# A change to a kernel

A Trainium2 kernel in raw Bass. Each change is traced through the code before it is run; then its result is given, and at the end why.

## The inputs

From the reference program:

~~~python
kernel_name = 'mk_gnn_ffn_d1_gnn_r8_0ffe34'
~~~

The reference program's inputs, by name, type and shape:

~~~text
x: float32 [6250, 256]
src: int32 [100000]
dst: int32 [100000]
L0_gnn_W: float32 [256, 256]
L0_gnn_att_src: float32 [8, 32]
L0_gnn_att_dst: float32 [8, 32]
L0_gnn_bias: float32 [256]
L0_gnn_ln_scale: float32 [256]
L0_gnn_ln_bias: float32 [256]
L0_ffn_W_gat: float32 [256, 16]
L0_ffn_att_src: float32 [4, 4]
L0_ffn_att_dst: float32 [4, 4]
L0_ffn_b_gat: float32 [16]
L0_ffn_ln_gamma: float32 [16]
L0_ffn_ln_beta: float32 [16]
L0_ffn_W1: float32 [4, 256, 512]
L0_ffn_b1: float32 [4, 512]
L0_ffn_W2: float32 [4, 512, 256]
L0_ffn_b2: float32 [4, 256]
L0_ffn_edge_index: int32 [2, 131072]
~~~

## The kernel

This version passes the check below. Parts that the changes do not touch are left out, as marked.

~~~python
import concourse.bass as bass
from concourse import mybir
from contextlib import ExitStack
N = 6250
T = 49
NP = T * 128
D = 256
BLK = 128
CH = 4
NSL = 4
CG = 8
HB = 512
HW = 576
SPREAD = 16.0
PRE2 = 24
# ... lines 16 to 26 left out
def build(nc, x_d, src_d, dst_d, W_d, as_d, ad_d, bias_d, lns_d, lnb_d, Wg_d, gas_d, gad_d, bg_d, gam_d, bet_d,
          W1_d, b1_d, W2_d, b2_d, ei_d, out_d):
    f32, i32, u32, i16, u16, f16, b16 = (mybir.dt.float32, mybir.dt.int32, mybir.dt.uint32, mybir.dt.int16, mybir.dt.uint16,
# ... lines 30 to 32 left out
    X = mybir.AxisListType.X
    ctx = ExitStack()
    with ctx:
        def sb(name, shape, dt=f32):
            return ctx.enter_context(nc.sbuf_tensor(name, shape, dt))
# ... lines 38 to 41 left out
        def sems(names):
            return [sem(n) for n in names.split()]
        flags = sb("flags", [1, 16], i32)
        g1, g2 = Graph(), Graph()
        g1.n, g1.E, g1.J, g1.H, g1.C = 1, 100000, 782, 8, 32
        g2.n, g2.E, g2.J, g2.H, g2.C = 2, 131072, 1024, 4, 4
        for q in (g1, g2):
# ... lines 49 to 53 left out
            q.K = -(-q.NCH // BLK)
            q.table = nc.dram_tensor(f"table{q.n}", (NP, q.R), f32).ap()
            q.asrc = nc.dram_tensor(f"asrc{q.n}", (NP, q.H), f32).ap()
            q.tm_d = nc.dram_tensor(f"tm{q.n}", (2 * q.K * 128,), i16).ap()
# ... lines 58 to 64 stand in the diff
        J1, K1, NC1 = g1.J, g1.K, g1.NCH
        J2, K2, NC2, W2 = g2.J, g2.K, g2.NCH, g2.W
        NG1 = NC1 // CG
        SECT = list(range(52, NC2 // W2, 2)) + [NC2 // W2]
        NSEC = len(SECT) - 1
        idx1f = sb("idx1", [128, 1664])
        g1.idx = idx1f[:, 0:NC1].bitcast(u32)
        g2.idx = sb("idx2", [128, NC2], u32)
# ... lines 73 to 79 stand in the diff
        acc1 = big[:, :].rearrange("p (t r) -> p t r", r=g1.R)
        acc2f = sb("acc2", [128, (T + 1) * g2.AR])
        acc2 = acc2f[:, :].rearrange("p (t r) -> p t r", r=g2.AR)
# ... lines 83 to 95 left out
        b2B = sb("b2B", [128, 4, D])
        b1c = sb("b1c", [128, 4, 4])
        iota = sb("iota", [128, 128])
        ident = sb("ident", [128, 128])
        ident16 = sb("ident16", [128, 128], b16)
        tri = sb("tri", [128, 128])
        ones = sb("ones", [128, 128])
        pidx = sb("pidx", [128, 9])
        rmask = sb("rmask", [128, 1])
        epsc = sb("epsc", [128, 1])
        iota16 = sb("iota16", [128, NC2], f16)
# ... lines 107 to 125 left out
        Sall = sb("Sall", [128, 3072])
# ... lines 127 to 129 left out
        STb = sb("STb", [128, 1024])
# ... lines 131 to 140 left out
        ad2 = big[:, T * g1.R:T * g1.R + 128].rearrange("p (c h) -> p c h", h=8)
# ... lines 142 to 145 left out
        pbank = [pb(f"pb{i}", [128, 512]) for i in range(8)]
# ... lines 147 to 165 left out
        Z16 = x_f[:, 6656:6752].bitcast(f16)[:, 0:177]
        selq = x_f[:, 6752:6784].bitcast(f16)[:, 0:T]
        sel2 = x_f[:, 6784:6784 + T]
        tri16 = x_f[:, 6848:6912].bitcast(f16)
# ... lines 170 to 175 left out
        Av = [x_f[:, 128 * n:128 * n + 64].bitcast(f16) for n in range(NB)]
        Ad = [x_f[:, 128 * n + 64:128 * n + 128].bitcast(f16) for n in range(NB)]
        Bv = [x_f[:, 512 + 288 * n:800 + 288 * n].bitcast(b16) for n in range(NB)]
        dcd = [x_f[:, 1664 + HW * n:1664 + HW * n + HW] for n in range(6)]
        W1s = early[:, 0:2048].rearrange("p (w k f) -> p w k f", w=2, k=2)
# ... lines 181 to 196 stand in the diff
        s_c, s_v, s_stage, s_cnt, p_tot, s_pair, p_flag, s_flag, s_fold = sems(
            "s_c s_v s_stage s_cnt p_tot s_pair p_flag s_flag s_fold")
        a_rs, s_mv, s_nb, a_xn, p_tr, v_xT, a_xT, p_ft, a_hc, v_tw = sems("a_rs s_mv s_nb a_xn p_tr v_xT a_xT p_ft a_hc v_tw")
        s_pk, p_pk, s_map, p_map, s_ready, s_tab = sems("s_pk p_pk s_map p_map s_ready s_tab")
        l_fu, l_su, l_ru, l_tmu, l_tmlu, s_fu, s_pu, s_tu = sems("l_fu l_su l_ru l_tmu l_tmlu s_fu s_pu s_tu")
        l_ta, l_tg = sems("l_ta1 l_ta2"), sems("l_tg1 l_tg2")
        xs = {n: sem("x_" + n) for n in ("v", "p", "z", "m", "go_p", "end_p")}
        l_g = sems("l_g0 l_g1")
        l_d1, s_dlT, v_oT, p_tp, a_w32, p_ad, v_z, a_ex, v_msg, p_sum, v_add = sems(
            "l_d1 s_dlT v_oT p_tp a_w32 p_ad v_z a_ex v_msg p_sum v_add")
        l_dr = sems("l_dr0 l_dr1")
        s_bF, v_mk, p_mk, s_dg, p_tot2, s_tm2, s_tails, s_base, p_ps, v_pk = sems(
            "s_bF v_mk p_mk s_dg p_tot2 s_tm2 s_tails s_base p_ps v_pk")
        s_lane, v_bv, a_av, p_pl, s_idx2 = sems("s_lane v_bv a_av p_pl s_idx2")
# ... lines 211 to 221 stand in the diff
        DONE2 = SECT[0] * W2
        def sort_order():
            yield 2000, [("keys",)]
# ... lines 225 to 243 left out
        for cost, step in sort_order():
# ... lines 245 to 249 left out
        for step, t in zip(sort_steps, due):
# ... lines 251 to 254 left out
        def ffn_order():
# ... lines 256 to 266 left out
            for bi in range(len(blk)):
                turns = ([up(bi + 1)] if bi + 1 < len(blk) else []) + [down(bi)]
                while turns:
                    for one in list(turns):
                        step = next(one, None)
                        if step is None:
                            turns.remove(one)
                        else:
                            yield step
                if blk[bi][1] == 12 and blk[bi][0] + 2 < 4:
                    yield [("weights", blk[bi][0] + 2)]
        ffn_steps = list(ffn_order())
        NFILL2 = 4 * CH * (SECT[0] + 2)
        taken = [PRE2 + n * PACE // 1000 for n in range(NFILL2 + 1)]
        LATE = min(taken[-1], len(ffn_steps))
        def ffn_at(n):
            return [op for s in ffn_steps[taken[n]:taken[n + 1]] for op in s]
        downs = {}
        for bi, (_, gi) in enumerate(blk):
# ... lines 286 to 299 stand in the diff
                for k in range(q.K):
# ... lines 301 to 307 stand in the diff
                s = ei % 2
                if ei >= 2:
                    sp.wait_ge(p_up, 4 * 13 * (ei - 1))
                else:
                    sp.wait_ge(s_tab, 2)
                    sp.wait_ge(a_hc, 2 * T)
                    sp.wait_ge(p_ft, 2 * T)
                    sp.wait_ge(l_h[0], 16 * 49)
                    sp.wait_ge(l_h[1], 16 * 49)
                sp.dma_start(W1s[:, s, :, :], W1_d[ei].rearrange("(k p) f -> p k f", p=128)).then_inc(l_w1[s], 16)
                if ei >= 2:
                    sp.wait_ge(p_dn, last_down[13 * (ei - 1) - 1] + 1)
                sp.dma_start(W2s[:, s, :, :], W2_d[ei].rearrange("(f p) d -> p f d", p=128)).then_inc(l_w1[s], 16)
            if op[0] == "down":
                _, bi, j = op
                n = downs[(bi, j)]
# ... lines 324 to 333 stand in the diff
                sp.dma_start(buf[0:127, :], ap[o:o + 127 * J1].rearrange("(p j) -> p j", j=J1)).then_inc(l_e1, 16)
                n = g1.E - 127 * J1 - o
                sp.dma_start(buf[127:128, 0:n], ap[o + 127 * J1:g1.E].rearrange("(p j) -> p j", p=1)).then_inc(l_e1, 16)
            for k in range(4):
                sp.dma_start(x_sb[:, 12 * k:12 * k + 12, :], xv[:, 12 * k:12 * k + 12, :]).then_inc(l_x, 16)
            sp.wait_ge(s_stage, 4)
            sp.dma_start(x_sb[0:N - 48 * 128, 48, :], x_d[48 * 128:N, :]).then_inc(l_x, 16)
            slow = dict(allow_slow_non_contiguous=True)
            sp.dma_start(Wt, W_d.rearrange("(k p) n -> p k n", p=128), **slow).then_inc(l_w, 16)
            sp.dma_start(Wx1[:, :, 0:D], W_d.rearrange("(k p) n -> p k n", p=128), **slow).then_inc(l_w, 16)
            sp.dma_start(Wx2[:, :, 0:16], Wg_d.rearrange("(k p) n -> p k n", p=128), **slow).then_inc(l_w, 16)
            for dst, srcap in ((attB[:, 0, :], as_d), (attB[:, 1, :], ad_d), (gatB[:, 0, :], gas_d), (gatB[:, 1, :], gad_d)):
                sp.dma_start(dst, srcap.rearrange("h c -> (h c)").partition_broadcast(128), **slow).then_inc(l_w, 16)
            for dst, srcap in ((biasB, bias_d), (lnsB, lns_d), (lnbB, lnb_d), (gB[:, 0, :], bg_d), (gB[:, 1, :], gam_d),
                               (gB[:, 2, :], bet_d)):
                sp.dma_start(dst, srcap.partition_broadcast(128), **slow).then_inc(l_w, 16)
# ... lines 350 to 385 left out
            for i in range(NG1):
                if i >= 2:
                    sp.wait_ge(v_oT, i - 1)
                sp.dma_start(DR[:, i % 2, :], dlT_d[CG * i:CG * i + CG, :].rearrange("c n -> (c n)").partition_broadcast(128)).then_inc(
                    l_dr[i % 2], 16)
                if i == MAPAT:
                    sp_tile_map(sp, g2, s_tm2, 1, l_tm2, l_tml2)
            sp.wait_ge(s_idx2, 2)
            for k in range(4):
# ... lines 395 to 400 stand in the diff
                sp.dma_start(g2.table[128 * i:128 * i + 128, :], hrow[:, m % 2, 0:g2.R]).then_inc(l_h[m % 2], 16)
# ... lines 402 to 419 stand in the diff
                if n < 24:
                    sp.wait_ge(v_out, 8 * n + 8)
                    sp.dma_start(out_d[n * 256:n * 256 + 256, :].rearrange("(t p) d -> p t d", p=128),
                                 x_sb[:, 2 * n:2 * n + 2, :]).then_inc(l_o, 16)
                else:
                    sp.wait_ge(v_out, 196)
                    sp.dma_start(out_d[48 * 128:N, :], x_sb[0:N - 48 * 128, 48, :]).then_inc(l_o, 16)
                if n + NY < 25:
                    yload(n + NY)
            sp.wait_ge(l_o, 16 * 25)
        def sp_true_peaks(sp, q, flagged, ready):
            reg = sp.alloc_register(f"sp_peak{q.n}")
            sp.wait_ge(s_flag, flagged)
            sp.load([reg], flags[0:1, q.n:q.n + 1])
            with sp.If_ne(reg, 0):
# ... lines 435 to 437 left out
        def g_true_peaks(g, q, flagged, ready):
            reg = g.alloc_register(f"g_peak{q.n}")
            rows = (big if q.n == 1 else early)[:, 0:q.NCH * q.H].rearrange("p (c h) -> p c h", h=q.H)
            g.wait_ge(s_flag, flagged)
            g.load([reg], flags[0:1, q.n:q.n + 1])
            with g.If_ne(reg, 0):
                g.wait_ge(s_ready, ready)
                g.wait_ge(l_ta[q.n - 1], 16)
                for c in range(q.NCH):
                    g.indirect_dma_start(out=rows[:, c, :], out_offset=None, in_=q.asrc,
                                         in_offset=bass.IndirectOffsetOnAxis(ap=q.idx[:, c:c + 1], axis=0)).then_inc(
                        l_tg[q.n - 1], 16)
            g.free_register(reg)
        def g_edges2(g, m, lo, hi, base):
            for i in range(lo, hi):
                s, r = i % 3, i - base
                if r >= 3:
                    g.wait_ge(m["v_ms"], 6 * (r - 2))
                for k in range(W2):
                    c = i * W2 + k
                    g.indirect_dma_start(out=Gt2[s][:, k, :], out_offset=None, in_=g2.table,
                                         in_offset=bass.IndirectOffsetOnAxis(ap=g2.idx[:, c:c + 1], axis=0)).then_inc(m["l_g"][s], 16)
        def pool_program(g):
            imp = dict(allow_small_or_imprecise_dtypes=True)
            g.iota(iota[:, :], [[1, 128]], base=0, channel_multiplier=0, **imp).then_inc(s_c, 1)
            g.iota(pidx[:, :], [[128, 9]], base=0, channel_multiplier=1, **imp).then_inc(s_c, 1)
            g.iota(iota16[:, :], [[1, NC2]], base=0, channel_multiplier=0, **imp).then_inc(s_c, 1)
# ... lines 465 to 474 left out
            for k in range(K1):
                for rb, rd in ((R1S, rowS_d), (R1D, rowD_d)):
                    g.indirect_dma_start(out=rb[:, k, :], out_offset=None, in_=rd,
                                         in_offset=bass.IndirectOffsetOnAxis(ap=pairu[:, k:k + 1], axis=0)).then_inc(l_blk, 16)
# ... lines 479 to 494 left out
            for i in range(NG1):
                for k in range(CG):
# ... lines 497 to 499 left out
                    g.indirect_dma_start(out=G1[:, i % 2, k, :], out_offset=None, in_=g1.table,
                                         in_offset=bass.IndirectOffsetOnAxis(ap=g1.idx[:, c:c + 1], axis=0)).then_inc(l_g[i % 2], 16)
            g_true_peaks(g, g2, 3, 2)
            g.wait_ge(s_tab, 2)
# ... lines 504 to 508 left out
            for n in range(NSEC):
                g.wait_ge(s_tails, NSEC)
                g.load([reg], flags[0:1, 4 + n:5 + n])
                with g.If_ne(reg, 0):
                    g.wait_ge(main2["v_ad"], DONE2)
                    g_edges2(g, tail2, SECT[n], SECT[n + 1], SECT[0])
            g.free_register(reg)
        def a_features(a, q, i, m, rs, nb):
            if i < T:
                if m >= 2:
                    a.wait_ge(p_tr, m - 1)
                a.activation(xn[:, i % 2, :], x_sb[:, i, :], ACT.Identity, scale=rs[:, i:i + 1], bias=nb[:, i:i + 1]).then_inc(a_xn, 1)
# ... lines 521 to 525 left out
            if 0 <= i - 2 < T:
# ... lines 527 to 530 left out
                a.copy(hrow[:, m2 % 2, 0:q.R], pbank[2 + m2 % 2][:, 0:q.R]).then_inc(a_hc, 1)
        def a_sort(a, op):
            if op[0] == "onehots":
# ... lines 534 to 539 left out
                a.activation(Ad[n], iota16[:, 0:128], ACT.Abs, scale=-1.0, bias=laneF[:, j:j + 1]).then_inc(a_av, 1)
                a.wait_ge(a_av, 2 * j + 1)
                a.activation(Av[n], Ad[n], ACT.Relu, scale=nuF[:, j:j + 1], bias=uF[:, j:j + 1]).then_inc(a_av, 1)
        def a_ffn(a, op):
            if op[0] == "up" and op[3] == 1:
                _, bi, f, _ = op
                ei, gi = blk[bi]
                n, nt, b = 4 * bi + f, groups[gi][1], 5 + (4 * bi + f) % 2
                a.wait_ge(p_up, n + 1)
                if bi >= 2:
# ... lines 550 to 575 stand in the diff
            a.activation(rs1[:, 0:T], mv1[:, 0:T, 1], ACT.Sqrt, bias=epsc[:, :]).then_inc(a_rs, 1)
            a.wait_ge(s_nb, 1)
            for i in range(T + 2):
                a_features(a, g1, i, i, rs1, nb1)
            for i in range(NG1 + 1):
                if i >= 1:
                    e = i - 1
                    a.wait_ge(v_z, 4 * e + 4)
                    a.activation(G1[:, e % 2, :, 256:264], z1b[:, e % 2, :, :], ACT.Exp).then_inc(a_ex, 1)
                if i < NG1:
                    a.wait_ge(p_tp, i + 1)
                    if i >= 2:
                        a.wait_ge(p_sum, CG * (i - 1))
                    a.copy(S1[:, i % 2, :, :].rearrange("p c n -> p (c n)"), pbank[0][:, :].bitcast(b16)).then_inc(a_w32, 1)
# ... lines 590 to 595 stand in the diff
                    if i >= 2:
                        a.wait_ge(v_f, 5 * (i - 2) + 3)
                    a.activation(xn[:, i % 2, :], x_sb[:, i, :], ACT.Identity, scale=rs1[:, i:i + 1],
# ... lines 599 to 604 left out
            for i in range(T + BT + 3):
# ... lines 606 to 608 left out
                if 0 <= i - 1 < T and ((i - 1) % BT == BT - 1 or i == T):
                    g = (i - 1) // BT
                    lo = g * BT
                    a.wait_ge(s_mv, 3 + g)
                    a.activation(rs3[:, lo:i], mv3[:, lo:i, 1], ACT.Sqrt, bias=epsc[:, :]).then_inc(a_rs, 1)
# ... lines 614 to 618 left out
            a.wait_ge(s_self, 1)
            a.activation(acc2[:, 0:T, 16:20], small4[:, :].rearrange("p (t h) -> p t h", h=4), ACT.Exp).then_inc(a_self, 1)
            a.wait_ge(s_start2, 1)
# ... lines 622 to 635 stand in the diff
                if n == LATE_SQRT:
                    a.wait_ge(s_sc, 1)
                    a.activation(late_ct, late_ct, ACT.Sqrt, scale=1.0 / 16, bias=epsc[:, :]).then_inc(a_sc, 1)
# ... lines 639 to 641 left out
                for step in ffn_steps[at:at + 2]:
                    for op in step:
                        a_ffn(a, op)
                at += 2
            for step in ffn_steps[at:]:
                for op in step:
                    a_ffn(a, op)
        BT = 7
# ... lines 650 to 655 left out
        gate = late2[:, 1176:1372].rearrange("p (t c) -> p t c", t=T)
        late_m1, late_ct = late2[:, 1372:1421], late2[:, 1421:1470]
        def fin_order():
            for i in range(T + 2):
                rows = [[("n", i), ("b", i), ("u", i)] if i < T else [], [("e", i - 1), ("s", i - 1)] if 0 <= i - 1 < T else [],
# ... lines 661 to 699 left out
        def p_peaks(pe, q, n):
            H = q.H
# ... lines 702 to 705 left out
        def peak_views(q):
            H = q.H
# ... lines 708 to 710 left out
        def p_true_peaks(pe, q, flagged, ready):
            H = q.H
            xd, xr, rows, Z, ZH = peak_views(q)
# ... lines 714 to 716 left out
            with pe.If_ne(reg, 0):
                pe.wait_ge(s_ready, ready)
                with pe.Fori(0, q.NCH) as i:
                    pe.wait_ge(xs["v"], 5)
                    for h in range(H):
                        pe.transpose(pbank[h // 4][:, 128 * (h % 4):128 * (h % 4) + 128], ZH[:, h, :], ident[:, :]).then_inc(xs["p"], 1)
# ... lines 723 to 757 left out
        def p_ffn(pe, op):
            if op[0] == "up":
                _, bi, f, k = op
                ei, gi = blk[bi]
                t0, nt = groups[gi]
                n, w, b = 4 * bi + f, ei % 2, 5 + (4 * bi + f) % 2
                if k == 0:
                    if f == 0 and gi == 0:
                        pe.wait_ge(l_w1[w], 32 * (ei // 2 + 1))
                    if n >= 2:
                        pe.wait_ge(a_gel, n - 1)
                t = pe.matmul(pbank[b][:, 0:nt * 128], W1s[:, w, k, f * 128:f * 128 + 128],
                              xT[:, t0:t0 + nt, k * 128:k * 128 + 128], start=k == 0, stop=k == 1)
                if k == 1:
                    t.then_inc(p_up, 1)
            if op[0] == "down":
                _, bi, j = op
                ei, gi = blk[bi]
                n, w = downs[(bi, j)], ei % 2
                b = (4, 7)[n % 2]
                if n >= 2:
                    pe.wait_ge(v_y, n - 1)
                for f in range(4):
                    if j == 0:
# ... lines 782 to 833 stand in the diff
            pe.matmul(pbank[0][:, 0:T], ones[:, :], cnt[:, :], start=True, stop=True).then_inc(p_tot, 1)
            pe.matmul(pbank[1][:, 0:T], tri[:, :], cnt[:, :], start=True, stop=True).then_inc(p_tot, 1)
            pe.matmul(pbank[2][:, 0:1], ones[:, :], small[:, 0:1], start=True, stop=True).then_inc(p_flag, 1)
# ... lines 837 to 840 left out
            for n, (b, w) in enumerate(((5, 0), (6, 1))):
                z3 = (tmp(4, f32, 896) if w == 0 else tmp(3, f32, 896)).rearrange("p (k n) -> p k n", n=128)
                for h, k0 in enumerate((0, 4)):
                    kn = min(4, K1 - k0)
                    pe.wait_ge(s_map, 1 if n == 0 and h == 0 else 1 + 2 * n + h)
                    for k in range(kn):
                        t = pe.transpose(pbank[b][:, k * 128:k * 128 + 128], z3[:, k0 + k, :], ident[:, :])
# ... lines 848 to 850 left out
            regs = [pe.alloc_register(f"per_{k}") for k in range(CG)]
            for i in range(NG1 + 1):
                if i < NG1:
                    if i == 0:
                        pe.wait_ge(s_tab, 1)
# ... lines 856 to 858 left out
                    if i >= 1:
                        pe.wait_ge(v_z, 4 * (i - 1) + 1)
# ... lines 861 to 863 left out
                    t.then_inc(p_ad, 1)
                    if i >= 1:
                        pe.wait_ge(a_w32, i)
                    for k in range(CG):
                        t = pe.transpose(pbank[0][:, :].bitcast(b16)[:, k * 128:k * 128 + 128], ST1[:, i % 2, k, :], ident16[:, :])
                    t.then_inc(p_tp, 1)
                for k in range(CG):
# ... lines 871 to 877 left out
                        pe.matmul(sbank[c % 3][:, 0:g1.R], S1[:, (i - 1) % 2, k, :], G1[:, (i - 1) % 2, k, :],
                                  start=True, stop=True).then_inc(p_sum, 1)
                    for op in sort_at(i * CG + k):
# ... lines 881 to 886 stand in the diff
                p_features(pe, g2, Wx2, i, T + i)
# ... lines 888 to 906 stand in the diff
                    p_ffn(pe, op)
        def vector_program(v):
# ... lines 909 to 929 left out
            def tile_counts(q, made):
# ... lines 931 to 934 left out
                if q.n == 2:
                    v.tensor_scalar(t128[:, 0:q.K], pidx[:, 0:q.K], q.cum[:, T - 1:T], -float(T), ALU.is_ge, ALU.mult).then_inc(*c.one())
                    v.wait_ge(*c.now())
                    v.tensor_tensor(tcn[:, 0:q.K], tcn[:, 0:q.K], t128[:, 0:q.K], ALU.add).then_inc(*c.one())
                    v.wait_ge(*c.now())
                v.tensor_scalar(tci[:, 0, 0:q.K], tcn[:, 0:q.K], float(q.AR), None, ALU.mult).then_inc(*c.one())
                v.wait_ge(*c.now())
                v.tensor_scalar(tci[:, 1, 0:q.K], tcn[:, 0:q.K], float(2 * q.H), None, ALU.mult).then_inc(made, 1)
# ... lines 943 to 945 left out
            v.memset(x_sb[:, T - 1, :], 0.0).then_inc(s_stage, 1)
# ... lines 947 to 952 left out
            for b in range(T):
                v.tensor_scalar(sc1, bF1, float(b), 0.0, ALU.is_equal, ALU.add, accum_out=cnt[:, b:b + 1]).then_inc(*c.one())
# ... lines 955 to 1054 left out
            for n, (b, w) in enumerate(((5, 0), (6, 1))):
                for h, k0 in enumerate((0, 4)):
                    kn = min(4, K1 - k0)
# ... lines 1058 to 1069 left out
            regs = [v.alloc_register(f"dvr_{k}") for k in range(2 * CG)]
# ... lines 1071 to 1088 left out
            def rows(i):
                s = i % 2
                v.wait_ge(l_dr[s], 16 * (i // 2 + 1))
                if i >= 2:
                    v.wait_ge(p_tp, i - 1)
                v.tensor_scalar(ST1[:, s, :, :].rearrange("p c n -> p (c n)"), DR[:, s, :], pidx[:, 0:1], None,
                                ALU.is_equal).then_inc(v_oT, 1)
# ... lines 1096 to 1172 left out
            for i in range(T + BT + 3):
                rows = []
# ... lines 1175 to 1319 left out
            v.tensor_reduce(m1, sc4, X, ALU.max).then_inc(*c.one())
# ... lines 1321 to 1345 left out
            v.tensor_reduce(ct, r1, X, ALU.add).then_inc(*c.one())
# ... lines 1347 to 1351 left out
            v.tensor_tensor(gate, r1, col(ct, 4), ALU.mult).then_inc(*c.one())
            for step in ffn_steps[at[0]:]:
                for op in step:
                    v_ffn(v, op)
            v.wait_ge(*c.now())
            for n in range(25):
                s = n % NY
                v.wait_ge(l_yr[s], 16 * (n // NY + 1))
                for j in range(1 if n == 24 else 2):
                    ti = 2 * n + j
# ... lines 1362 to 1368 stand in the diff
            v.reciprocal(rs[:, lo:hi], rs[:, lo:hi]).then_inc(*c.one())
            v.wait_ge(*c.now())
            v.scalar_tensor_tensor(nb[:, lo:hi], mv[:, lo:hi, 0], -1.0, rs[:, lo:hi], ALU.mult, ALU.mult).then_inc(s_nb, 1)
        def v_unsorted(v, c, shift7, prefix, padded_chunks, offsets, tile_counts):
            reg = v.alloc_register("v_flag0")
            v.wait_ge(s_flag, 1)
            v.load([reg], flags[0:1, 0:1])
            kept, c.sem, c.n = (c.sem, c.n), s_xv, 0
            with v.If_ne(reg, 0):
# ... lines 1378 to 1390 left out
                for b in range(T):
                    v.tensor_scalar(masku, bF1, float(b), None, ALU.is_equal).then_inc(*c.one())
# ... lines 1393 to 1412 left out
        def shift_table(v, c, q, n):
            H = q.H
            tabv = q.tab[:, 0:T * 2 * H].rearrange("p (t w) -> p t w", t=T)
            v.wait_ge(*c.now())
            v.tensor_reduce(small[:, 0:H], asall[:, :, 0:H].rearrange("p t h -> p h t"), X, ALU.max).then_inc(*c.one())
            v.tensor_reduce(small[:, H:2 * H], asall[:, :, 0:H].rearrange("p t h -> p h t"), X, ALU.min).then_inc(*c.one())
# ... lines 1419 to 1421 left out
            v.tensor_reduce(small[0:2 * H, 16:17], pbank[4][0:2 * H, 0:128], X, ALU.max).then_inc(*c.one())
            v.wait_ge(*c.now())
            v.tensor_scalar(small[0:2 * H, 0:2 * H], ident[0:2 * H, 0:2 * H], small[0:2 * H, 16:17], None, ALU.mult).then_inc(s_pk, 1)
# ... lines 1425 to 1435 left out
        def finish_shift(v, c, q):
            H = q.H
# ... lines 1438 to 1455 left out
        def v_true_peaks(v, q, own):
            H = q.H
            xd, xr, rows, Z, ZH = peak_views(q)
# ... lines 1459 to 1500 left out
        def v_sort(v, c, op, tile_counts):
# ... lines 1502 to 1647 left out
            if op[0] == "onehots":
# ... lines 1649 to 1651 left out
                v.tensor_scalar(Bv[j % NB], iota16[:, 0:HW], winF[:, j:j + 1], bE[:, j:j + 1], ALU.is_equal, ALU.mult).then_inc(v_bv, 1)
            if op[0] == "decode":
                w, step = op[1], op[2]
                R, E, M, L, A, Q = (t.bitcast(i32) for t in dcd)
# ... lines 1656 to 1677 left out
                if step == 2:
# ... lines 1679 to 1684 left out
                    v.tensor_scalar(Af, E, 0.0, 512.0, ALU.is_equal, ALU.mult).then_inc(*c.one())
# ... lines 1686 to 1689 left out
                if step == 3:
                    if w == 0:
                        o = slice(0, HW)
                    else:
                        reg = v.alloc_register("v_half")
                        v.load([reg], flags[0:1, 15:16])
                        o = bass.ds(v.snap(reg, min_val=0, max_val=NC2 - HW), HW)
                        v.free_register(reg)
# ... lines 1698 to 1700 left out
                    v.tensor_copy(g2.dl[:, o], Lf).then_inc(*c.one())
                    v.tensor_copy(g2.dl16[:, o], Lf).then_inc(s_idx2, 1)
                    v.wait_ge(*c.now())
                    v.wait_ge(s_idx2, w + 1)
                    if w == 1:
                        v.sem_inc(s_ready, 1)
        def v_ffn(v, op):
            if op[0] == "down":
# ... lines 1709 to 1734 stand in the diff
                    v.wait_ge(m["a_ex"], r - 1)
                v.tensor_tensor(z, G[:, :, 16:20], ad2[:, :, 0:4], ALU.add).then_inc(m["v_z"], 1)
                v.wait_ge(m["v_z"], 4 * r + 2)
                v.scalar_tensor_tensor(z, z, 0.2, z, ALU.mult, ALU.max).then_inc(m["v_z"], 1)
                v.wait_ge(m["v_z"], 4 * r + 3)
                v.tensor_tensor(z, z, ad2[:, :, 4:8], ALU.subtract).then_inc(m["v_z"], 1)
            def messages(i):
                r, G = i - base, Gt2[i % 3]
                hv = G[:, :, 0:16].rearrange("p c (h k) -> p c h k", k=4)
                parts = [Mb[i % 2][:, :, w, :] for w in range(3)]
                v.wait_ge(m["a_ex"], r + 1)
                v.tensor_tensor(hv, hv, G[:, :, 16:20].unsqueeze(3).broadcast_to([128, W2, 4, 4]), ALU.mult).then_inc(m["v_ms"], 1)
                v.wait_ge(m["v_ms"], 6 * r + 1)
                if r >= 2:
                    v.wait_ge(m["p_sm"], W2 * (r - 1))
                v.tensor_copy(parts[0], G).then_inc(m["v_ms"], 1)
                v.wait_ge(m["v_ms"], 6 * r + 2)
                v.tensor_tensor(G, G, parts[0], ALU.subtract).then_inc(m["v_ms"], 1)
                v.wait_ge(m["v_ms"], 6 * r + 3)
                v.tensor_copy(parts[1], G).then_inc(m["v_ms"], 1)
                v.wait_ge(m["v_ms"], 6 * r + 4)
                v.tensor_tensor(G, G, parts[1], ALU.subtract).then_inc(m["v_ms"], 1)
                v.wait_ge(m["v_ms"], 6 * r + 5)
                v.tensor_copy(parts[2], G).then_inc(m["v_ms"], 1)
            def whole(n):
                v.wait_ge(m["p_sm"], 8 * (n - 2 * base) + 8)
                v.tensor_reduce(sums2[n % 2], pbank[2 + n % 2][:, 0:480].rearrange("p (c w r) -> p c r w", w=3, r=20), X,
                                ALU.add).then_inc(m["v_wh"], 1)
            def add(c):
                rc = c - base * W2
                rg = 4 * (c // CH % 2)
                if c % CH == 0:
                    v.load(regs[rg:rg + 4], g2.tm[0:1, c:c + CH])
                if rc % 8 == 0:
                    v.wait_ge(m["v_wh"], rc // 8 + 1)
                if rc:
                    v.wait_ge(m["v_ad"], rc)
                o = acc2f[:, bass.ds(v.snap(regs[rg + c % CH], min_val=0, max_val=T * g2.AR), 20)]
# ... lines 1773 to 1787 stand in the diff
                            if n % 8 == 0:
                                whole(n // 8 - 1)
                            add(n - 8)
                        if fill:
                            for op in ffn_at(nf):
                                v_ffn(v, op)
                            nf += 1
            whole(hi * 2 - 1)
            for n in range(hi * W2 - 8, hi * W2):
                add(n)
            for r in regs:
                v.free_register(r)
# ... lines 1800 to 1802 left out
        def _(e):
            sync_program(e)
        @block.scalar
        def _(e):
            scalar_program(e)
        @block.vector
        def _(e):
            vector_program(e)
        @block.tensor
        def _(e):
            tensor_program(e)
        @block.gpsimd
        def _(e):
# ... lines 1816 to 1834 left out
~~~

## The check

Each version is built for the chip and then run in the instruction-level simulator with its race detector on. The run must end, and the outputs must be finite and agree with the reference within bounds. A version can fail by a data race, a semaphore race, a deadlock, NaN or inf, wrong values, a read of memory that it has not written, or a refusal by the build. The simulator fills memory that was never written with NaN and refuses most reads of bytes that still belong to an earlier tile.

## Change 1, to the kernel above

~~~diff
--- before.py
+++ after.py
@@ -58,7 +58,8 @@
             q.dl = sb(f"dl{q.n}", [128, q.NCH])
             q.dl16 = sb(f"dlh{q.n}", [128, q.NCH], f16) if q.n == 2 else None
             q.tab = sb(f"tab{q.n}", [128, (T + 1) * 2 * q.H])
-            q.tm = sb(f"tmr{q.n}", [1, 2 * q.K * 128], i16)
+            q.tmf = sb(f"tmr{q.n}", [128, 2 * q.K * 128], i16)
+            q.tm = q.tmf[0:1, :]
             q.cum = sb(f"cum{q.n}", [128, q.n * T])
             q.flagrow = sb(f"fr{q.n}", [1, 8])
             q.peak = sb(f"peak{q.n}", [128, 2 * q.H])
@@ -73,7 +74,7 @@
         slots1 = nc.dram_tensor("slots1", (NC1 * BLK, 2), i32).ap()
         rowS_d = nc.dram_tensor("rowS", (J1, BLK), i32).ap()
         rowD_d = nc.dram_tensor("rowD", (J1, BLK), i32).ap()
-        Y_d = nc.dram_tensor("Y", (NP, 4, D), f32).ap()
+        Y_d = nc.dram_tensor("Y", (25, 4, 128, 2 * D), f32).ap()
         big = sb("big", [128, (T + 1) * g1.R])
         x_f = sb("x_sb", [128, T * D])
         x_sb = x_f[:, :].rearrange("p (t d) -> p t d", d=D)
@@ -181,16 +182,22 @@
         W2s = early[:, 2048:4096].rearrange("p (w f d) -> p w f d", w=2, f=4)
         Gt2 = [z.rearrange("p (c r) -> p c r", r=20) for z in (g1.dl[:, 0:320], g1.dl[:, 320:640], g1.tab[:, 0:320])]
         Mb = [z.bitcast(b16).rearrange("p (c w r) -> p c w r", w=3, c=W2) for z in (g1.tab[:, 320:800], early[:, 4096:4576])]
-        S2 = Sall[:, :].bitcast(b16).rearrange("p (s c n) -> p s c n", s=3, c=W2)
-        ST2 = STb[:, 0:512].bitcast(b16).rearrange("p (s c n) -> p s c n", s=2, c=CH)
+        S2 = Sall[:, 0:2048].bitcast(b16).rearrange("p (s c n) -> p s c n", s=2, c=W2)
+        DR2 = Sall[:, 2048:3072].bitcast(f16).rearrange("p (s n) -> p s n", s=2)
+        ST2 = STb[:, :].bitcast(b16).rearrange("p (s c n) -> p s c n", s=2, c=8)
+        dlT2 = STb[:, 448:1024].bitcast(f16).rearrange("p (k n) -> p k n", n=128)
+        dlT2_d = nc.dram_tensor("dlT2", (K2 * 128, 128), f16).ap()
         tab3f = g2.dl[:, 0:600].bitcast(b16)
+        tabw = g2.dl[:, 600:984].bitcast(b16).rearrange("p (s n) -> p s n", s=2)
         z2 = [z.rearrange("p s c h -> p (s c h)")[:, 0:64].rearrange("p (c h) -> p c h", h=4) for z in (zb, zc)]
         hh = Gb[:, :, :, :].rearrange("p s c r -> p (s c r)")[:, 0:4096].rearrange("p (s f n) -> p s f n", s=2, f=4)
-        Yb = idx1f[:, 0:1536].rearrange("p (s t d) -> p s t d", s=3, t=2)
+        Yb = [z.rearrange("p (t d) -> p t d", t=2)
+              for z in (idx1f[:, 0:512], idx1f[:, 512:1024], idx1f[:, 1024:1536], g1.tmf[:, 0:1024].bitcast(f32))]
+        NYB = len(Yb)
         groups = [(4 * i, 4) for i in range(12)] + [(48, 1)]
         blk = [(ei, gi) for ei in range(4) for gi in range(13)]
         NY = 6
-        Yr = big[:, 0:NY * 2048].rearrange("p (s t e d) -> p s t e d", s=NY, t=2, e=4)
+        Yr = big[:, 0:NY * 2048].rearrange("p (s e t d) -> p s e t d", s=NY, e=4, t=2)
         l_e1, l_e2, l_x, l_w, l_row, l_blk, l_tm1, l_tml1, l_tm2, l_tml2 = sems(
             "l_e1 l_e2 l_x l_w l_row l_blk l_tm1 l_tml1 l_tm2 l_tml2")
         l_h = sems("l_h0 l_h1")
@@ -211,11 +218,13 @@
         l_x2 = sems("l_x2_0 l_x2_1 l_x2_2 l_x2_3 l_x2_4")
         s_xz, a_x1, v_f, a_eu, v_st, a_ln, v_l, s_raw = sems("s_xz a_x1 v_f a_eu v_st a_ln v_l s_raw")
         s_self, a_self, s_start2 = sems("s_self a_self s_start2")
-        names2 = "v_oh p_tp a_st p_ad v_z a_ex v_ms p_sm v_wh v_ad"
+        names2 = "v_st v_oh a_tw p_ad v_z a_ex v_ms p_sm v_wh v_ad"
         main2 = dict(zip(names2.split(), sems(" ".join(n + "2" for n in names2.split()))))
         tail2 = dict(zip(names2.split(), sems(" ".join(n + "z" for n in names2.split()))))
         main2["l_g"], tail2["l_g"] = sems("l_gg0 l_gg1 l_gg2"), sems("l_gz0 l_gz1 l_gz2")
-        l_w1, l_y = sems("l_w10 l_w11"), sems("l_y0 l_y1 l_y2")
+        main2["l_dr"], tail2["l_dr"] = sems("l_dq0 l_dq1"), sems("l_dz0 l_dz1")
+        p_d2, a_d2, l_d2 = sems("p_d2 a_d2 l_d2")
+        l_w1, l_y = sems("l_w10 l_w11"), sems("l_y0 l_y1 l_y2 l_y3")
         p_up, a_gel, p_dn, v_y = sems("p_up a_gel p_dn v_y")
         s_sc, a_sc, v_out, l_o = sems("s_sc a_sc v_out l_o")
         l_yr = sems("l_yr0 l_yr1 l_yr2 l_yr3 l_yr4 l_yr5")
@@ -286,14 +295,14 @@
             for j in range(groups[gi][1]):
                 downs[(bi, j)] = len(downs)
         last_down = {bi: downs[(bi, groups[gi][1] - 1)] for bi, (_, gi) in enumerate(blk)}
-        stores, slot_of, slot_uses = {}, {}, [0, 0, 0]
+        stores, slot_of = {}, {}
         ny = 0
         for (bi, j), n in downs.items():
             slot_of[n] = ny
             if j % 2 or groups[blk[bi][1]][1] == 1:
-                stores[n] = (ny % 3, 16 * (ny // 3 + 1))
+                stores[n] = ny % NYB
                 ny += 1
-        y_end = [16 * len([1 for s, _ in stores.values() if s == k]) for k in range(3)]
+        y_end = [16 * len([1 for s in stores.values() if s == k]) for k in range(NYB)]
         def sp_tile_map(sp, q, made, value, lt, ll):
             sp.wait_ge(made, value)
             for w in range(2):
@@ -301,7 +310,7 @@
                     sp.dma_start(q.tm_d[(w * q.K + k) * 128:(w * q.K + k + 1) * 128].rearrange("(p o) -> p o", o=1),
                                  tci[:, w, k:k + 1]).then_inc(lt, 16)
             sp.wait_ge(lt, 16 * 2 * q.K)
-            sp.dma_start(q.tm[:, :], q.tm_d.rearrange("(a n) -> a n", a=1)).then_inc(ll, 16)
+            sp.dma_start(q.tm, q.tm_d.rearrange("(a n) -> a n", a=1)).then_inc(ll, 16)
         def sp_ffn(sp, op):
             if op[0] == "weights":
                 ei = op[1]
@@ -324,10 +333,28 @@
                 if n in stores:
                     ei, gi = blk[bi]
                     t0, nt = groups[gi]
-                    ti, k, sl = t0 + j, (1 if nt == 1 else 2), stores[n][0]
+                    ti, k, sl = t0 + j, (1 if nt == 1 else 2), stores[n]
                     sp.wait_ge(v_y, n + 1)
-                    sp.dma_start(Y_d[(ti - k + 1) * 128:(ti + 1) * 128, ei, :].rearrange("(t p) d -> p t d", p=128),
-                                 Yb[:, sl, 0:k, :]).then_inc(l_y[sl], 16)
+                    sp.dma_start(Y_d[ti // 2, ei, :, 0:k * D], Yb[sl][:, 0:k, :].rearrange("p t d -> p (t d)")).then_inc(l_y[sl], 16)
+        def sp_rows2(sp, m, n, base):
+            r = n - 2 * base
+            if r >= 2:
+                sp.wait_ge(m["v_st"], r - 1)
+            sp.dma_start(DR2[:, n % 2, :], dlT2_d[8 * n:8 * n + 8, :].rearrange("c n -> (c n)").partition_broadcast(128)).then_inc(
+                m["l_dr"][n % 2], 16)
+        def sp_edges2(sp, m, lo, hi, base, fill):
+            nf = 0
+            sp_rows2(sp, m, 2 * lo, base)
+            sp_rows2(sp, m, 2 * lo + 1, base)
+            for i in range(lo, hi + 2):
+                for u in range(4):
+                    if u in (1, 2) and i + 1 < hi:
+                        sp_rows2(sp, m, 2 * i + 1 + u, base)
+                    for k in range(CH):
+                        if fill:
+                            for op in ffn_at(nf):
+                                sp_ffn(sp, op)
+                            nf += 1
         def sync_program(sp):
             sp.wait_ge(s_stage, 3)
             for buf, ap, o in ((src1, src_d, 0), (dst1, dst_d, 0), (nxt1, dst_d, 1)):
@@ -395,6 +422,9 @@
                 sp.dma_start(x_sb[:, 12 * k:12 * k + 12, :], xv[:, 12 * k:12 * k + 12, :]).then_inc(l_x2[k], 16)
             sp.wait_ge(s_xz, 1)
             sp.dma_start(x_sb[0:N - 48 * 128, 48, :], x_d[48 * 128:N, :]).then_inc(l_x2[4], 16)
+            sp.wait_ge(a_d2, 3)
+            sp.dma_start(dlT2_d[0:1024, :].rearrange("(k p) n -> p k n", p=128), dlT2[:, 0:8, :]).then_inc(l_d2, 16)
+            sp.dma_start(dlT2_d[1024:NC2, :], dlT2[0:NC2 - 1024, 8, :]).then_inc(l_d2, 16)
             for i in range(T):
                 m = T + i
                 sp.wait_ge(a_hc, m + 1)
@@ -402,18 +432,31 @@
             sp_true_peaks(sp, g2, 3, 1 + 1)
             sp_ffn(sp, ("weights", 0))
             sp_ffn(sp, ("weights", 1))
-            for step in ffn_steps:
+            sp.wait_ge(l_d2, 32)
+            for step in ffn_steps[0:PRE2]:
+                for op in step:
+                    sp_ffn(sp, op)
+            sp_edges2(sp, main2, 0, SECT[0], 0, True)
+            reg = sp.alloc_register("sp_tail")
+            for n in range(NSEC):
+                sp.wait_ge(s_tails, NSEC)
+                sp.load([reg], flags[0:1, 4 + n:5 + n])
+                with sp.If_ne(reg, 0):
+                    sp.wait_ge(main2["v_ad"], DONE2)
+                    sp_edges2(sp, tail2, SECT[n], SECT[n + 1], SECT[0], False)
+            sp.free_register(reg)
+            for step in ffn_steps[LATE:]:
                 for op in step:
                     sp_ffn(sp, op)
             sp.wait_ge(p_dn, len(downs))
-            for k in range(3):
+            for k in range(NYB):
                 sp.wait_ge(l_y[k], y_end[k])
             def yload(n):
                 s, k = n % NY, (1 if n == 24 else 2)
                 if n >= NY:
                     sp.wait_ge(v_out, 8 * (n - NY) + 8)
-                sp.dma_start(Yr[:, s, 0:k, :, :].rearrange("p t e d -> p t (e d)"),
-                             Y_d[256 * n:256 * n + 128 * k, :, :].rearrange("(t p) e d -> p t (e d)", p=128)).then_inc(l_yr[s], 16)
+                sp.dma_start(Yr[:, s, :, 0:k, :].rearrange("p e t d -> p e (t d)"),
+                             Y_d[n, :, :, 0:k * D].rearrange("e p c -> p e c")).then_inc(l_yr[s], 16)
             for n in range(NY):
                 yload(n)
             for n in range(25):
@@ -550,26 +593,36 @@
                     a.wait_ge(p_dn, last_down[bi - 2] + 1)
                 a.activation(hh[:, bi % 2, f, 0:nt * 128], pbank[b][:, 0:nt * 128], ACT.Gelu,
                              bias=b1c[:, ei, f:f + 1]).then_inc(a_gel, 1)
-        def a_edges2(a, m, lo, hi, base, fill):
+        def a_edges2(a, m, lo, hi, base, fill, tag):
+            regs = [a.alloc_register(f"acr{tag}_{k}") for k in range(W2)]
             nf = 0
+            def tables(i, u):
+                r = i - base
+                if u == 0:
+                    a.load(regs, g2.tm[0:1, i * W2:i * W2 + W2])
+                    if r >= 2:
+                        a.wait_ge(m["p_ad"], 4 * (r - 2) + 4)
+                for k in range(u * CH, u * CH + CH):
+                    t = a.copy(tabw[:, i % 2, 24 * k:24 * k + 24],
+                               tab3f[:, bass.ds(a.snap(regs[k], min_val=0, max_val=T * 24), 24)])
+                t.then_inc(m["a_tw"], 1)
+            for u in range(4):
+                tables(lo, u)
             for i in range(lo, hi + 2):
                 for u in range(4):
-                    if i < hi:
-                        n = 4 * (i - base) + u
-                        a.wait_ge(m["p_tp"], n + 1)
-                        if n >= 2:
-                            a.wait_ge(m["p_ad"], n - 1)
-                        a.copy(ST2[:, n % 2, :, :].rearrange("p c n -> p (c n)"),
-                               pbank[0][:, :].bitcast(b16)[:, 0:CH * 128]).then_inc(m["a_st"], 1)
                     if u == 0 and lo <= i - 1 < hi:
                         r = i - 1 - base
                         a.wait_ge(m["v_z"], 4 * r + 4)
                         a.activation(Gt2[(i - 1) % 3][:, :, 16:20], z2[(i - 1) % 2], ACT.Exp).then_inc(m["a_ex"], 1)
+                    if i + 1 < hi:
+                        tables(i + 1, u)
                     for k in range(CH):
                         if fill:
                             for op in ffn_at(nf):
                                 a_ffn(a, op)
                             nf += 1
+            for r in regs:
+                a.free_register(r)
         def scalar_program(a):
             a.wait_ge(s_c, 9)
             a.wait_ge(s_mv, 1)
@@ -590,6 +643,10 @@
                 for k in range(CG):
                     for op in sort_at(i * CG + k):
                         a_sort(a, op)
+            for h, (kn, rows) in enumerate(((4, 128), (4, 128), (1, NC2 - 1024))):
+                a.wait_ge(p_d2, h + 1)
+                a.copy(dlT2[0:rows, 4 * h:4 * h + kn, :].rearrange("p k n -> p (k n)"),
+                       pbank[5 + h][0:rows, 0:128 * kn]).then_inc(a_d2, 1)
             for i in range(T + 2):
                 if i < T:
                     a.wait_ge(l_x2[i // 12], 16)
@@ -622,14 +679,16 @@
             for step in ffn_steps[0:PRE2]:
                 for op in step:
                     a_ffn(a, op)
-            a_edges2(a, main2, 0, SECT[0], 0, True)
+            a.wait_ge(s_tab, 2)
+            a.wait_ge(l_tml2, 16)
+            a_edges2(a, main2, 0, SECT[0], 0, True, "b")
             reg = a.alloc_register("a_tail")
             for n in range(NSEC):
                 a.wait_ge(s_tails, NSEC)
                 a.load([reg], flags[0:1, 4 + n:5 + n])
                 with a.If_ne(reg, 0):
                     a.wait_ge(main2["v_ad"], DONE2)
-                    a_edges2(a, tail2, SECT[n], SECT[n + 1], SECT[0], False)
+                    a_edges2(a, tail2, SECT[n], SECT[n + 1], SECT[0], False, f"z{n}")
             a.free_register(reg)
             at = LATE
             for n in range(1, LATE_OPS + 1):
@@ -782,52 +841,40 @@
                         pe.wait_ge(a_gel, 4 * bi + f + 1)
                     t = pe.matmul(pbank[b][:, 0:D], hh[:, bi % 2, f, j * 128:j * 128 + 128], W2s[:, w, f, :], start=f == 0, stop=f == 3)
                 t.then_inc(p_dn, 1)
-        def p_edges2(pe, m, lo, hi, base, fill, tag):
-            regs = [pe.alloc_register(f"per{tag}_{k}") for k in range(4)]
+        def p_edges2(pe, m, lo, hi, base, fill):
             nf = 0
-            def adst(n):
+            def lookups(n):
                 i, u = divmod(n, 4)
                 r = i - base
-                pe.load(regs, g2.tm[0:1, n * CH:n * CH + CH])
-                pe.wait_ge(m["a_st"], n - 4 * base + 1)
-                if r >= 1:
-                    pe.wait_ge(m["v_z"], 4 * (r - 1) + 1)
-                for k in range(CH):
-                    o = (u * CH + k) * 24
-                    t = pe.matmul(pbank[1][:, o:o + 24], ST2[:, n % 2, k, :],
-                                  tab3f[:, bass.ds(pe.snap(regs[k], min_val=0, max_val=T * 24), 24)], start=True, stop=True)
+                pe.wait_ge(m["a_tw"], n - 4 * base + 1)
+                pe.wait_ge(m["v_st"], 2 * r + u // 2 + 1)
+                if r >= 2:
+                    pe.wait_ge(m["v_z"], 4 * (r - 2) + 1)
+                for k in range(u * CH, u * CH + CH):
+                    t = pe.matmul(pbank[i % 2][:, 24 * k:24 * k + 24], ST2[:, k // 8, k % 8, :], tabw[:, i % 2, 24 * k:24 * k + 24],
+                                  start=True, stop=True)
                 t.then_inc(m["p_ad"], 1)
             for i in range(lo, hi + 2):
                 for u in range(4):
-                    if i < hi:
-                        n = 4 * (i - base) + u
-                        pe.wait_ge(m["v_oh"], n + 1)
-                        if n >= 1:
-                            pe.wait_ge(m["a_st"], n)
-                        for k in range(CH):
-                            t = pe.transpose(pbank[0][:, :].bitcast(b16)[:, k * 128:k * 128 + 128], S2[:, i % 3, u * CH + k, :],
-                                             ident16[:, :])
-                        t.then_inc(m["p_tp"], 1)
-                    if u == 0 and lo <= i - 1 < hi:
-                        adst(4 * i - 1)
-                    if u and i < hi:
-                        adst(4 * i + u - 1)
                     for k in range(CH):
                         c = (i - 2) * W2 + u * CH + k
                         if c >= lo * W2:
                             rc = c - base * W2
                             if u == 0 and k == 0:
                                 pe.wait_ge(m["v_ms"], 6 * (i - 2 - base) + 6)
+                            if k == 0:
+                                pe.wait_ge(m["v_oh"], 4 * (i - 2 - base) + u + 1)
                             if rc >= 16 and rc % 8 == 0:
                                 pe.wait_ge(m["v_wh"], rc // 8 - 1)
-                            pe.matmul(pbank[2 + c // 8 % 2][:, c % 8 * 60:c % 8 * 60 + 60], S2[:, (i - 2) % 3, u * CH + k, :],
+                            pe.matmul(pbank[2 + c // 8 % 2][:, c % 8 * 60:c % 8 * 60 + 60], S2[:, i % 2, u * CH + k, :],
                                       Mb[i % 2][:, u * CH + k, :, :], start=True, stop=True).then_inc(m["p_sm"], 1)
+                        if k == 2 and u >= 2 and i < hi:
+                            lookups(4 * i + 2 * u - 4)
+                            lookups(4 * i + 2 * u - 3)
                         if fill:
                             for op in ffn_at(nf):
                                 p_ffn(pe, op)
                             nf += 1
-            for r in regs:
-                pe.free_register(r)
         def tensor_program(pe):
             pe.wait_ge(s_c, 9)
             pe.wait_ge(s_cnt, 1)
@@ -881,6 +928,12 @@
                         p_sort(pe, op)
             for r in regs:
                 pe.free_register(r)
+            pe.wait_ge(s_idx2, 2)
+            for k in range(K2):
+                n = min(128, NC2 - 128 * k)
+                t = pe.transpose(pbank[5 + k // 4][0:n, 128 * (k % 4):128 * (k % 4) + 128], g2.dl[:, 128 * k:128 * k + n], ident[:, :])
+                if k % 4 == 3 or k == K2 - 1:
+                    t.then_inc(p_d2, 1)
             for i in range(T + 1):
                 if i == 0:
                     pe.wait_ge(v_add, NC1)
@@ -888,19 +941,18 @@
             p_peaks(pe, g2, 1)
             p_true_peaks(pe, g2, 3, 2)
             pe.wait_ge(s_tab, 2)
-            pe.wait_ge(l_tml2, 16)
             pe.wait_ge(s_start2, 1)
             for step in ffn_steps[0:PRE2]:
                 for op in step:
                     p_ffn(pe, op)
-            p_edges2(pe, main2, 0, SECT[0], 0, True, "b")
+            p_edges2(pe, main2, 0, SECT[0], 0, True)
             reg = pe.alloc_register("p_tail")
             for n in range(NSEC):
                 pe.wait_ge(s_tails, NSEC)
                 pe.load([reg], flags[0:1, 4 + n:5 + n])
                 with pe.If_ne(reg, 0):
                     pe.wait_ge(main2["v_ad"], DONE2)
-                    p_edges2(pe, tail2, SECT[n], SECT[n + 1], SECT[0], False, f"z{n}")
+                    p_edges2(pe, tail2, SECT[n], SECT[n + 1], SECT[0], False)
             pe.free_register(reg)
             for step in ffn_steps[LATE:]:
                 for op in step:
@@ -1362,7 +1414,7 @@
                     for ei in range(4):
                         if ei:
                             v.wait_ge(v_out, 4 * ti + ei)
-                        v.scalar_tensor_tensor(x_sb[:, ti, :], Yr[:, s, j, ei, :], gate[:, ti, ei:ei + 1], x_sb[:, ti, :],
+                        v.scalar_tensor_tensor(x_sb[:, ti, :], Yr[:, s, ei, j, :], gate[:, ti, ei:ei + 1], x_sb[:, ti, :],
                                                ALU.mult, ALU.add).then_inc(v_out, 1)
         def rstd(v, c, mv, rs, nb, lo, hi, n):
             v.wait_ge(a_rs, n)
@@ -1709,26 +1761,33 @@
                 _, bi, j = op
                 ei = blk[bi][0]
                 n = downs[(bi, j)]
-                sl = slot_of[n] % 3
+                sl = slot_of[n] % NYB
                 v.wait_ge(p_dn, n + 1)
-                if slot_of[n] >= 3:
-                    v.wait_ge(l_y[sl], 16 * (slot_of[n] // 3))
-                v.tensor_tensor(Yb[:, sl, j % 2, :], pbank[(4, 7)[n % 2]][:, 0:D], b2B[:, ei, :], ALU.add).then_inc(v_y, 1)
+                if slot_of[n] >= NYB:
+                    v.wait_ge(l_y[sl], 16 * (slot_of[n] // NYB))
+                v.tensor_tensor(Yb[sl][:, j % 2, :], pbank[(4, 7)[n % 2]][:, 0:D], b2B[:, ei, :], ALU.add).then_inc(v_y, 1)
         def v_edges2(v, m, lo, hi, base, fill, tag):
             regs = [v.alloc_register(f"dvr{tag}_{k}") for k in range(8)]
             nf = 0
             def onehot(n):
                 i, u = divmod(n, 4)
                 r = n - 4 * base
-                if r >= 12:
-                    v.wait_ge(m["p_sm"], (r - 12) * CH + CH)
-                v.tensor_tensor(S2[:, i % 3, u * CH:u * CH + CH, :], iota16[:, 0:128].unsqueeze(1).broadcast_to([128, CH, 128]),
+                if r >= 8:
+                    v.wait_ge(m["p_sm"], (r - 8) * CH + CH)
+                v.tensor_tensor(S2[:, i % 2, u * CH:u * CH + CH, :], iota16[:, 0:128].unsqueeze(1).broadcast_to([128, CH, 128]),
                                 g2.dl16[:, n * CH:n * CH + CH].unsqueeze(2).broadcast_to([128, CH, 128]),
                                 ALU.is_equal).then_inc(m["v_oh"], 1)
+            def rows(i, h):
+                r = 2 * (i - base) + h
+                v.wait_ge(m["l_dr"][h], 16 * (i - base + 1))
+                if r >= 2:
+                    v.wait_ge(m["p_ad"], 2 * (r - 2) + 2)
+                v.tensor_scalar(ST2[:, h, :, :].rearrange("p c n -> p (c n)"), DR2[:, h, :], pidx[:, 0:1], None,
+                                ALU.is_equal).then_inc(m["v_st"], 1)
             def score(i):
                 r, G, z = i - base, Gt2[i % 3], z2[i % 2]
                 v.wait_ge(m["p_ad"], 4 * r + 4)
-                v.tensor_reduce(ad2, pbank[1][:, 0:W2 * 24].rearrange("p (c w h) -> p c h w", w=3, h=8), X, ALU.add).then_inc(m["v_z"], 1)
+                v.tensor_reduce(ad2, pbank[i % 2][:, 0:W2 * 24].rearrange("p (c w h) -> p c h w", w=3, h=8), X, ALU.add).then_inc(m["v_z"], 1)
                 v.wait_ge(m["v_z"], 4 * r + 1)
                 v.wait_ge(m["l_g"][i % 3], 16 * W2 * (len([k for k in range(base, i + 1) if k % 3 == i % 3])))
                 if r >= 2:
@@ -1773,15 +1832,15 @@
                 v.tensor_tensor(o, o, sums2[c // 8 % 2][:, c % 8, :], ALU.add).then_inc(m["v_ad"], 1)
             v.wait_ge(l_tml2, 16)
             for i in range(lo, hi + 2):
-                if i == lo:
-                    onehot(4 * i)
                 if lo <= i - 2:
                     messages(i - 2)
                 for u in range(4):
-                    if i < hi and 4 * i + u + 1 < 4 * hi:
-                        onehot(4 * i + u + 1)
+                    if i < hi and u < 2:
+                        rows(i, u)
                     if u == 0 and lo <= i - 1 < hi:
                         score(i - 1)
+                    if lo <= i - 1 < hi:
+                        onehot(4 * (i - 1) + u)
                     for k in range(CH):
                         n = (i - 2) * W2 + u * CH + k
                         if n - 8 >= lo * W2:
~~~

### Trace

1. The hunks in order.
 - `q.tm` becomes row 0 of a [128, n] tensor `tmf`. `Y_d` is reshaped to (25, 4, 128, 512).
 - `S2` drops to two slots (Sall 0:2048), and `DR2` takes Sall 2048:3072. `ST2` takes all of STb, and `dlT2` aliases STb 448:1024. `dlT2_d` and `tabw` (g2.dl 600:984) are new. `Yb` has four slots, the fourth in `g1.tmf`. `Yr` is reordered.
 - Semaphores `v_st`, `a_tw`, `l_dr`, `p_d2`, `a_d2`, `l_d2` and a fourth `l_y` arrive; `p_tp` and `a_st` of layer 2 go.
 - Store slots count modulo 4. SP gains `sp_rows2` and `sp_edges2`, with FFN stores interleaved.
 - ACT copies table rows to `tabw` and evacuates the transposed `dl`. PE drops per-tile transposes and alternates lookup banks 0 and 1. Vector builds `ST2` from broadcast rows, and one-hots move one tile later.

2. Shapes. `ST2` is 1024 fp32 words = 2048 bf16 = 2·8·128. `S2` is 4096 bf16 = 2·16·128. `DR2` is 2048 fp16 = 2·1024. `dlT2` is 576 words = 1152 fp16 = 9·128. `tabw` is 384 words = 768 bf16 = 2·384, and 384 = 16·24. `dlT2[0:NC2 - 1024, 8, :]` and the nine-column `pidx` need NC2 between 1025 and 1152, so column 984 exists in `g2.dl`. `tmf` grows only in partition count, which costs no bytes per partition. With J=782, K1 is at least 7, so the 1024 int16 taken for `Yb[3]` (512 fp32) fit in at least 1792.

3. Are the transposed rows right? PE waits `s_idx2` 2, so both decode windows are written. Transpose k puts chunk rows 128k.. into `pbank[5 + k//4]`, at columns 128(k%4). Increments come after k=3, 7, 8, which are the three `p_d2` values ACT waits for. ACT copies rows into `dlT2[0:rows, 4h:4h+kn, :]`, so partition p of plane k is chunk 128k+p. The store `"(k p) n -> p k n"` keeps that. fp32 PSUM to fp16 SBUF is a legal ACT output, and the values are small integers. The last piece uses matching row counts on both sides. Correct data.

4. Can banks 5 to 7 still be in use? The left-out lines fix `sbank`, so that part cannot be decided. The sort's readers end before `s_idx2` 2. Later, FFN "up" writes banks 5 and 6 after `l_w1`. That DMA is issued by SP after `sp.wait_ge(a_d2, 3)`, so the ACT reads are finished.

5. `dlT2` overlaps `ST2`: can `rows` overwrite it early? The two stores raise `l_d2` to 32, SP waits 32 before the first `sp_rows2`, and `rows` waits `l_dr`. Both the read and the DRAM read-after-write are closed. Against the old `ST1`, ACT writes `dlT2` after `p_d2`, which follows every layer-1 transpose on PE. The Trainium skill's TensorE page says matmuls complete in program order.

6. `tabw` overlaps `g2.dl`. The `dl` transposes finish before `p_d2` 3, which ACT awaited. ACT then waits `s_tab` 2 and `l_tml2` 16 before `tables`, and `s_start2` stands earlier, so `tab3f` and the map are written. The PE wait on `l_tml2` went together with PE's register loads, so nothing there needs it.

7. DR2 slots. At SP trip i, u=1 issues n=2i+2 with wait `v_st` ≥ 2i+1, which is `rows(i,0)` at vector (i,0). At u=2, n=2i+3 waits 2i+2, from vector (i,1). For i=0 these are 1 and 2. Vector `rows(i,h)` waits `16*(i+1)` on a semaphore with one DMA per tile, and the next DMA on it starts only after that wait passed. A count therefore has a single meaning.

8. ST2, S2 and lookup banks. `rows` for r=2 waits `p_ad` 2 and for r=3 waits 4, exactly the lookups of half 0 and half 1 of tile 0; PE issues two at u=2 and two at u=3. `lookups(4i+2u-4)` gives 4i, 4i+1 and then 4i+2, 4i+3, each with `v_st` 2r+1 or 2r+2. Bank i%2 is reused after `v_z` 4(r-2)+1, the reduce two tiles back, so PE writing tile i and vector reducing tile i-1 sit in different banks. One-hot group 8 waits `p_sm` 4, the four products of tile 0 group 0. PE at trip i waits `v_oh` 4(i-2)+u+1, produced at vector trip i-1. All hold for a middle trip such as i=20: SP awaits `v_st` 41, and vector has produced it at (20,0).

9. Could the new interleaving cycle? Per trip i: vector messages(i-2) need `a_ex` from ACT trip i-1; score(i-1) needs PE trip i-1; PE lookups need ACT tables from trip i-1 and vector rows at u=0,1; SP needs vector rows one position earlier. FFN operations sit at the same `nf` on all queues: 54 trips of 16, matching NFILL2=4·4·54. Every wait points to an earlier position. The last trips i=52, 53 issue no rows or tables and the guards agree. No cycle.

10. Tail sections. Each engine waits `main2["v_ad"]` DONE2 before reuse; the r counts run from base 52. In section two, r=4, SP waits `v_st` 3 and then 4, both already reached after section one. ACT's prologue for r=2 waits `p_ad` 4. These rely on sections being taken contiguously, as the old r counts did.

11. ACT `tables`: four copies, with only the last incrementing `a_tw`. Can PE read an earlier copy unfinished? The Trainium skill calls ScalarE's queue strict FIFO. All four precede the increment on one engine and write separate columns, and ACT never reads them back. The increment covers them if completion is in order; this is the least firm point. Overwrite is guarded by `p_ad` 4(r-2)+4, and the offsets are the same map entries PE used.

12. Y. A store of pair ti//2 writes columns 0:kD, and the load reads the same pair, all four experts, columns 0:kD. The half row of pair 24 is never read. `Yr[:, s, ei, j, :]` matches the new layout. The slot wait `16*(slot//4)` equals earlier stores of that slot; `y_end` covers all four. Layer-1 use of `g1.tm` ended before the FFN began.

13. Newly used memory during layer 2 includes STb 512:1024, and SP writes Sall 2048:3072 after `s_tab` 2 and the weight loads. Other aliases of these buffers are left out, and no printed line conflicts.

14. Forecast: no fault was followed to a failure. The riskiest new access is the DMA rewrite of `DR2` beside vector's reads, closed by `sp.wait_ge(m["v_st"], r - 1)`; the single increment over four ACT copies leaves some doubt. A pass is expected.

Verdict before the run: it passes the check (chance of passing: 76 in 100).

### Result

The version passed the check. It also gave the right result on a Trainium2 chip.

## Why change 1 passed

A near version produced NaN or inf:

~~~text
NonfiniteError: STb has 1070 nonfinite elements, 0.7256401909722222%
~~~

From that version to this one:

~~~diff
--- before.py
+++ after.py
@@ -424,5 +424,6 @@
             sp.dma_start(x_sb[0:N - 48 * 128, 48, :], x_d[48 * 128:N, :]).then_inc(l_x2[4], 16)
             sp.wait_ge(a_d2, 3)
-            sp.dma_start(dlT2_d.rearrange("(k p) n -> p k n", p=128), dlT2).then_inc(l_d2, 16)
+            sp.dma_start(dlT2_d[0:1024, :].rearrange("(k p) n -> p k n", p=128), dlT2[:, 0:8, :]).then_inc(l_d2, 16)
+            sp.dma_start(dlT2_d[1024:NC2, :], dlT2[0:NC2 - 1024, 8, :]).then_inc(l_d2, 16)
             for i in range(T):
                 m = T + i
@@ -432,5 +433,5 @@
             sp_ffn(sp, ("weights", 0))
             sp_ffn(sp, ("weights", 1))
-            sp.wait_ge(l_d2, 16)
+            sp.wait_ge(l_d2, 32)
             for step in ffn_steps[0:PRE2]:
                 for op in step:
@@ -643,7 +644,8 @@
                     for op in sort_at(i * CG + k):
                         a_sort(a, op)
-            for h, kn in enumerate((4, 4, 1)):
+            for h, (kn, rows) in enumerate(((4, 128), (4, 128), (1, NC2 - 1024))):
                 a.wait_ge(p_d2, h + 1)
-                a.copy(dlT2[:, 4 * h:4 * h + kn, :].rearrange("p k n -> p (k n)"), pbank[5 + h][:, 0:128 * kn]).then_inc(a_d2, 1)
+                a.copy(dlT2[0:rows, 4 * h:4 * h + kn, :].rearrange("p k n -> p (k n)"),
+                       pbank[5 + h][0:rows, 0:128 * kn]).then_inc(a_d2, 1)
             for i in range(T + 2):
                 if i < T:
~~~

The place most easily broken is the last piece of the transposed `dl`. PE fills only `pbank[5 + k // 4][0:n, ...]` with `n = min(128, NC2 - 128 * k)`, so in plane 8 the bank rows from `NC2 - 1024` up receive no transpose output. Two lines keep them out: ACT copies `pbank[5 + h][0:rows, 0:128 * kn]` with `NC2 - 1024` rows for the third piece, and SP stores `dlT2[0:NC2 - 1024, 8, :]` as a separate DMA. `l_d2` therefore reaches 32, which `sp.wait_ge(l_d2, 32)` awaits.

The near version copied `pbank[5 + h][:, 0:128 * kn]` on all partitions and stored all of `dlT2`. Its message fits that DMA: 1070 / 0.7256401909722222% is 147456 = 128·9·128, the whole `dlT2` view of `STb`. 1070 is not a multiple of 128, so the bad values are not simply whole unwritten rows; earlier bank contents that overflow in fp16 are likely, and the message does not say.

The deciding rule, from the check and message: in the simulator the elements that a DMA reads from its source must hold nothing nonfinite, even where they are padding. `sp_rows2` loads chunk rows only below `NC2`, so the padding was never consumed; harm on a chip is unlikely (not run). The other orderings hold by the waits in steps 5 to 8.

The trace in hindsight. The forecast was right. Step 3 decided it: "The last piece uses matching row counts on both sides" closes the near version's fault, though the step speaks of data placement and not of the unwritten bank rows behind it. Step 5 correctly carried both stores to `l_d2` 32.

One sentence of step 9 is false as written: "Every wait points to an earlier position." ACT's `v_z` wait at u=0 of trip i is met by vector's `score(i - 1)` at that same position, and ACT's FFN wait on `p_up` for n + 1, vector's on `p_dn` and SP's on `v_y` are met by the same operation at the same `nf`. Those producers wait only for earlier work, save vector's wait on `p_dn`, which is met by PE's same operation, so "No cycle" stands.

Recounts agree: `v_st` 41 at i=20, 54 trips of 16, waits 3 and 4 in the second tail section, 1792 map elements at least. Step 4 on `sbank`, step 5 on the place of `ST1`, the layer-1 end of `g1.tm` in step 12 and the aliases in step 13 rest on left-out lines. The pass settles step 11's doubt over one increment for four ACT copies in the simulator; the chip's right result is one observation.

To carry over. When a transpose leaves a partial last block and its result is staged through a copy and a DMA, check that the copy and the store both stop at the rows the transpose wrote, and that the completion count matches any DMA split.
